# Graph network: dense node layers, edge aggregation, layer norm, three GIN layers

A Trainium2 kernel in raw Bass, and a series of changes to it. Each change is traced through the code, then its result is given.

The kernel is written for each engine separately, and explicit semaphores order all work between engines. A dense pass of 50 steps over 49 pairs of blocks, up to 512 nodes each, runs tanh layers, a layer norm, three further linear layers and a second layer norm, and `sp` stores the results to `g_tab` and `out`. `schedule` puts the preparation parts between dense steps: the check whether the edges are sorted, a conditional sort, the run marks in `keep`, the ranks and the coefficients. Eight phases then pass over 28 blocks of 448 edges, where `pool` gathers rows, `act` scales them or applies functions, `pe` turns and multiplies, `dve` scans sums along runs of equal destination, and `sp` moves state to and from DRAM. `phase_run` overlaps these stages by block lags from -1 upwards, with buffers in pairs chosen by q and some first and last steps unrolled around a `Fori`.

## The inputs

The reference program's inputs, by name, type and shape:

~~~text
x: float32 [50000, 128]
src: int32 [12500]
dst: int32 [12500]
edge_attr_2: float32 [12500, 2]
L0_gnn_W1: float32 [256, 256]
L0_gnn_b1: float32 [256]
L0_gnn_W2: float32 [512, 256]
L0_gnn_b2: float32 [256]
L0_gnn_W3: float32 [512, 128]
L0_gnn_b3: float32 [128]
L1_gnn_Wl: float32 [3, 2, 128]
L1_gnn_bl: float32 [3, 128]
L1_gnn_W: float32 [3, 128, 128]
L1_gnn_b: float32 [3, 128]
~~~

## The kernel

This version passes the check below. Parts that the changes do not touch are left out, as marked.

~~~python
import concourse.bass as bass
from concourse import mybir
from contextlib import ExitStack
N = 50000
E = 12500
D = 128
H = 256
P = 128
DT, DR = 4, 128
DB = DT * DR
PAIRS = (N // DB + 1) // 2
TAIL_T, TAIL_R = 3, 112
ST, SR = 4, 112
SB = ST * SR
EP = -(-E // SB) * SB
BLOCKS = EP // SB
COLS = EP // SR
assert COLS == SR and BLOCKS % 2 == 0
assert (2 * PAIRS - 1) * DB + TAIL_T * TAIL_R == N
PAD_NODE = N + EP
TAB_ROWS = N + EP + 2
ZERO_ROW = EP
CHUNK = EP // 8
INIT_COLS = -(-TAB_ROWS // P)
EPS = 1e-5
SLOPE = 0.01
MAGIC = float(0x5F3759DF)
NEWTON = 3
RSQRT_LINKS = 2 + 3 * NEWTON
LN_LINKS = 3 + RSQRT_LINKS
L1, L2, L3, L4, L5, G1, G2, G3 = range(8)
PHASES = 8
HIDDEN = (L1, L2, L3, L4)
GIN = (G1, G2, G3)
SPLIT = (L2, L3, L4)
PARTS = {"check": 1, "flag": 2, "sort": 3, "runs0": 4, "runs1": 5, "rows": 6, "columns": 7,
         "coefficients": 28}
CHUNKS = 8
SORT_CHUNK = 8 * SR
SORT_CHUNKS = EP // SORT_CHUNK
assert EP % SORT_CHUNK == 0
PLACE = 2.0 ** -14
assert EP < 1 / PLACE
def gnn_kernel(nc, x, x_turned, src, dst, attr_t, w1, b1, w2, b2, w3, b3, wl, bl, wg, bg, out):
    f32, f32r, bf16, i32 = mybir.dt.float32, mybir.dt.float32r, mybir.dt.bfloat16, mybir.dt.int32
    ALU = mybir.AluOpType
    ACT = mybir.ActivationFunctionType
    ctx = ExitStack()
    with ctx:
        def sb(name, shape, dt=f32):
            return ctx.enter_context(nc.sbuf_tensor(name, shape, dt))
        def sem(name):
            return ctx.enter_context(nc.semaphore(name))
        def sems(name):
            return [sem(f"{name}{q}") for q in range(2)]
        def dram(name, shape, dt=f32):
            return nc.dram_tensor(name, shape, dt, kind="Internal").ap()
        def wait(eng, s, count):
            if not (isinstance(count, int) and count <= 0):
                eng.wait_ge(s, count)
# ... lines 61 to 109 left out
        out_idx = [sb(f"out_idx{q}", [SR, ST], i32) for q in range(2)]
        tab_now = [sb(f"tab_now{q}", [SR, 2 * ST, 2]) for q in range(2)]
        violations = sb("violations", [SR, COLS])
        column_of_ones = sb("column_of_ones", [P, 1])
        flag_row = sb("flag_row", [1, COLS])
        flag_f = sb("flag_f", [1, 1])
        flag_i = sb("flag_i", [1, 1], i32)
        rs_a = sb("rs_a", [P, COLS])
        rs_b = sb("rs_b", [P, COLS])
        x_t = [[sb(f"x_t{q}{v}", [P, DB]) for v in range(2)] for q in range(2)]
        h_t = [[sb(f"h_t{q}{v}", [P, 2, DB]) for v in range(2)] for q in range(2)]
        z_t = [sb(f"z_t{q}", [P, DB]) for q in range(2)]
        y_rows = [sb(f"y_rows{q}", [P, DT, D]) for q in range(2)]
        y_t = [sb(f"y_t{q}", [P, DB]) for q in range(2)]
        u_t = [sb(f"u_t{q}", [P, DB]) for q in range(2)]
        g_t = [[sb(f"g_t{q}{v}", [P, DB]) for v in range(2)] for q in range(2)]
        g_rows_pair = [sb(f"g_rows_pair{q}", [P, 2 * DT, D]) for q in range(2)]
        g_rows = [[g_rows_pair[q][:, g * DT:(g + 1) * DT, :] for q in range(2)] for g in range(2)]
        z2_t = [sb(f"z2_t{q}", [P, DB]) for q in range(2)]
        out_rows = [sb(f"out_rows{q}", [P, DT, D]) for q in range(2)]
        stats = sb("stats", [P, 2 * DT, 6])
        mean_var = sb("mean_var", [P, 2 * DT, 2])
        rstd = sb("rstd", [P, 2 * DT])
        ln_a = sb("ln_a", [P, 2 * DT])
        ln_b = sb("ln_b", [P, 2 * DT])
        got = [sb(f"got{q}", [SR, ST, H]) for q in range(2)]
        scaled = [sb(f"scaled{q}", [SR, ST, H]) for q in range(2)]
        state = [sb(f"state{q}", [P, 2, SB]) for q in range(2)]
        res = [u_t[q][:, 0:SB] for q in range(2)]
        agg = [h_t[q][0][:, :, 0:SB] for q in range(2)]
        new = [h_t[q][1][:, :, 0:SB] for q in range(2)]
        state_hi, state_lo, agg_hi, agg_lo = (
            [sb(f"{name}{q}", [P, 2, SB], f32r) for q in range(2)]
            for name in ("state_hi", "state_lo", "agg_hi", "agg_lo"))
        lin = [z_t[q][:, 0:SB] for q in range(2)]
        msg = [y_t[q][:, 0:SB] for q in range(2)]
        attr = [sb(f"attr{q}", [3, SB]) for q in range(2)]
        new_rows = [g_rows_pair[q][:SR, :, :].rearrange("p (j a) f -> p j (a f)", a=2) for q in range(2)]
        mm = [[ctx.enter_context(nc.psum_tensor(f"mm{q}{i}", [P, 512], f32)) for i in range(2)]
              for q in range(2)]
        ga = [ctx.enter_context(nc.psum_tensor(f"ga{i}", [P, 512], f32)) for i in range(2)]
        tr = [ctx.enter_context(nc.psum_tensor(f"tr{i}", [P, 512], f32)) for i in range(2)]
        weights_in = sem("weights_in")
        scratch_in = sem("scratch_in")
        pads_set = sem("pads_set")
        pads_in = sem("pads_in")
        ident_zero, ident_set = sem("ident_zero"), sem("ident_set")
        chunk_in, keep_done = sem("chunk_in"), sem("keep_done")
        rank_done, rank_out = sem("rank_done"), [sem(f"rank_out{q}") for q in range(2)]
        init_set, init_out = sem("init_set"), sem("init_out")
        rows_in, rows_cast = sem("rows_in"), sem("rows_cast")
        cols_t, cols_done = sem("cols_t"), sem("cols_done")
        dve_link = sem("dve_link")
        slot_made, index_made = sem("slot_made"), sem("index_made")
        scattered, tab_got = sems("scattered"), sems("tab_got")
        staged, out_staged = sem("staged"), sem("out_staged")
        tab_read = sem("tab_read")
        coef_made = sem("coef_made")
        pe_left, act_left, dve_left = sem("pe_left"), sem("act_left"), sem("dve_left")
        x_loaded = [sems(f"x_loaded{q}") for q in range(2)]
        violations_made, violations_summed, flag_made = sem("violations_made"), sem("violations_summed"), sem("flag_made")
        flag_summed = sem("flag_summed")
        pre_in, pre_out = sems("pre_in"), sems("pre_out")
        sort_cols_in, sort_chunk_in, sort_chunk_read = sem("sort_cols_in"), sem("sort_chunk_in"), sem("sort_chunk_read")
        sort_iota, sort_link, sort_differences, sort_counted = (
            sem("sort_iota"), sem("sort_link"), sem("sort_differences"), sem("sort_counted"))
        sort_placed, sort_staged, sort_scattered = sem("sort_placed"), sem("sort_staged"), sem("sort_scattered")
        sort_rows_in, sort_cast, sort_stored = sem("sort_rows_in"), sem("sort_cast"), sem("sort_stored")
        layer_mm, h_ready = sem("layer_mm"), sem("h_ready")
        y_mm, z_ready, z_turned, ln1_done = sem("y_mm"), sem("z_ready"), sem("z_turned"), sem("ln1_done")
        y_turned, y_t_ready = sem("y_turned"), sem("y_t_ready")
        g_mm, u_ready, g_ready = sem("g_mm"), sem("u_ready"), sem("g_ready")
# ... lines 182 to 198 left out
        PADS = 4 + 2 + EP // CHUNK + 2
# ... lines 200 to 204 left out
        def if_unsorted(eng):
            eng.wait_ge(flag_made, 1)
            return eng.If(eng.value_load(flag_i[0:1, 0:1]) > 0)
# ... lines 208 to 218 left out
            def alone():
                k = steps.pop(0)
                body(k, k % 2, k // 2)
# ... lines 222 to 227 left out
                    body(2 * i, 0, i)
                    body(2 * i + 1, 1, i)
                del steps[:2 * twos]
            while steps:
                alone()
        class Step:
            def __init__(self, i, par):
                self.i, self.par = i, par
            def block(self, lag):
                par, half = (self.par - lag) % 2, self.i + (self.par - lag) // 2
                b = 2 * half + par
                if isinstance(b, int) and not 0 <= b < BLOCKS:
                    return None
                return b, par, half
        def phase_run(eng, body, more=0):
            peeled = 2
            for s in range(-1, 2 * peeled):
                body(Step(s // 2, s % 2))
            with eng.Fori(peeled, BLOCKS // 2 - 1) as i:
                body(Step(i, 0))
                body(Step(i, 1))
            for s in range(BLOCKS - 2, BLOCKS + 2 + more):
                body(Step(s // 2, s % 2))
        def dma_count(per_block, phase, half):
            before = sum(per_block.get(p, 0) for p in range(phase)) * (BLOCKS // 2)
            return 16 * (before + per_block[phase] * (half + 1))
        GOT = {p: 4 for p in range(PHASES)} | {L1: 1}
        ONCE_L1_G1 = {L1: 1, G1: 1}
        STATE = {L2: 1, L3: 1, L4: 1, L5: 1, G2: 1, G3: 1}
        STATE_OUT = {L1: 1, L2: 1, L3: 1, L4: 1, G1: 1, G2: 1}
        RES = {L5: 1, G3: 1}
        ROWS_OUT = {p: 1 for p in range(G3)}
        GIN_ONCE = {G1: 1, G2: 1, G3: 1}
        def schedule(dense, phase, part):
            k = 0
            for what, upto in PARTS.items():
                dense(k, upto - k)
                k = upto
                part(what)
            dense(k, PAIRS + 1 - k)
            for p in range(PHASES):
                phase(p)
        class Turnstile:
            def __init__(self, eng, mine):
                self.eng, self.mine, self.n = eng, mine, 0
# ... lines 273 to 278 left out
        def _(sp):
# ... lines 280 to 296 left out
            def edges():
                sp.dma_start(row(dst_x[1:1 + E]), row(dst)).then_inc(scratch_in, 16)
                sp.dma_start(row(src_x[0:E]), row(src)).then_inc(scratch_in, 16)
                sp.dma_start(attr_x[0:2, 0:E], attr_t).then_inc(scratch_in, 16)
                sp.wait_ge(pads_set, 5)
                sp.dma_start(row(dst_x[0:1]), slot_i[0:1, 0:1]).then_inc(pads_in, 16)
                sp.dma_start(row(dst_x[1 + E:1 + EP]), dst_chunk[0:1, 0:pad]).then_inc(pads_in, 16)
                sp.dma_start(row(dst_x[1 + EP:2 + EP]), x_dst_idx[0:1, 0:1]).then_inc(pads_in, 16)
                sp.dma_start(row(src_x[E:EP]), src_idx[0:1, 0:pad]).then_inc(pads_in, 16)
                for r in range(2):
                    sp.dma_start(attr_x[r:r + 1, E:EP], ones[0:1, 0:pad]).then_inc(pads_in, 16)
                for c in range(CHUNKS):
                    sp.dma_start(attr_x[2:3, c * CHUNK:(c + 1) * CHUNK], ones[:, :]).then_inc(pads_in, 16)
                for t in h_tab:
                    sp.dma_start(t[EP:EP + P, :], zero_rows[:, :]).then_inc(pads_in, 16)
                sp.wait_ge(scratch_in, 48)
                sp.wait_ge(pads_in, 16 * PADS)
                dst_rows()
                sp.wait_ge(init_set, 1)
                sp.dma_start(node_tab.rearrange("(p c) w -> p c w", p=P),
                             node_init[:, :, :]).then_inc(init_out, 16)
            def dst_rows():
                sp.dma_start(rows_i[:, 0, :], square(dst_x[1:1 + EP])).then_inc(rows_in, 16)
                sp.dma_start(rows_i[:, 1, :], square(dst_x[2:2 + EP])).then_inc(rows_in, 16)
            def put_ranks(c):
                sp.wait_ge(rank_done, c + 1)
                sp.dma_start(row(rank_x[c * CHUNK:(c + 1) * CHUNK]),
                             rank_row[:, c % 2, :]).then_inc(rank_out[c % 2], 16)
            def sort():
                column = lambda a: a.rearrange("(t p) -> p t", p=SR)
                with nc.allow_non_contiguous_dma(reason="the edges' tables by column, once"):
                    for to, of in ((rows_i[:, 0, :], dst_x[1:1 + EP]), (rows_i[:, 1, :], src_x[0:EP]),
                                   (cols_f[:, 0, :], attr_x[0]), (cols_f[:, 1, :], attr_x[1])):
                        sp.dma_start(to, column(of)).then_inc(sort_cols_in, 16)
                for c in range(SORT_CHUNKS):
                    wait(sp, sort_chunk_read, c)
                    at = 1 + c * SORT_CHUNK
                    sp.dma_start(dst_chunk[:, 0:SORT_CHUNK],
                                 row(dst_x[at:at + SORT_CHUNK]).to_broadcast([P, SORT_CHUNK])
                                 ).then_inc(sort_chunk_in, 16)
                sp.wait_ge(sort_scattered, 16 * COLS)
                sp.dma_start(edge_rows, sorted_x.rearrange("(t p) w -> t p w", p=SR)).then_inc(sort_rows_in, 16)
                sp.wait_ge(sort_cast, 1)
                for to, of in ((dst_x[1:1 + EP], rows_i[:, 0, :]), (src_x[0:EP], rows_i[:, 1, :]),
                               (attr_x[0], cols_f[:, 0, :]), (attr_x[1], cols_f[:, 1, :])):
                    sp.dma_start(square(to), of).then_inc(sort_stored, 16)
                sp.wait_ge(sort_stored, 64)
            def part(what):
                if what == "check":
                    edges()
                if what == "sort":
                    with if_unsorted(sp):
                        sort()
                if what.startswith("runs"):
                    at = int(what[-1]) * CHUNKS // 2
                    for c in range(at, at + CHUNKS // 2):
                        wait(sp, keep_done, c)
                        sp.dma_start(dst_chunk[:, :],
                                     row(dst_x[c * CHUNK:(c + 1) * CHUNK + 1]).to_broadcast([P, CHUNK + 1])
                                     ).then_inc(chunk_in, 16)
                        if c > at:
                            put_ranks(c - 1)
                    put_ranks(at + CHUNKS // 2 - 1)
                if what == "rows":
                    dst_rows()
                    sp.dma_start(rows_i[:, 2, :], square(src_x[0:EP])).then_inc(rows_in, 16)
                    for q in range(2):
                        sp.wait_ge(rank_out[q], 16 * CHUNKS // 2)
                    sp.dma_start(rows_f[:, 3, :], square(rank_x[0:EP])).then_inc(rows_in, 16)
            def load_x(k, v):
                for q, tiles, rows in dense_blocks(k):
                    wait(sp, z_ready, 2 * k + q - 3)
                    if tiles == DT:
                        of = x_turned[:, 0:(2 * PAIRS - 1) * DB].rearrange("f (b c) -> b f c", c=DB)[2 * k + q]
                    else:
                        of = x_turned[:, N - tiles * rows:N]
                    sp.dma_start(x_t[q][v][:, 0:tiles * rows], of).then_inc(x_loaded[q][v], 16)
            def dense(first, n):
                def body(k, v, half):
                    if isinstance(k, int) and k == 0:
                        load_x(0, 0)
                        load_x(1, 1)
                        return
                    if not isinstance(k, int) or k < PAIRS - 1:
                        load_x(k + 1, 1 - v)
                    p = k - 1
                    for q, tiles, rows in dense_blocks(p):
                        sp.wait_ge(ln1_done, 2 * p + q + 1)
                        sp.dma_start(dense_view(g_tab[0], p, q, tiles, rows),
                                     y_rows[q][:rows, :tiles, :]).then_inc(y_stored[q], 16)
                    for g in range(2):
                        for q, tiles, rows in dense_blocks(p):
                            sp.wait_ge(g_rows_ready, 4 * p + 2 * g + q + 1)
                            sp.dma_start(dense_view(g_tab[1 + g], p, q, tiles, rows),
                                         g_rows[g][q][:rows, :tiles, :]).then_inc(g_stored[g][q], 16)
                    for q, tiles, rows in dense_blocks(p):
                        sp.wait_ge(ln2_done, 2 * p + q + 1)
                        sp.dma_start(dense_view(out, p, q, tiles, rows),
                                     out_rows[q][:rows, :tiles, :]).then_inc(out_stored[q], 16)
                dense_run(sp, first, n, body)
            def phase(ph):
# ... lines 398 to 401 left out
                def body(s):
                    if at := s.block(-1):
                        b, q, half = at
                        n = n0 + b
                        if ph == G1 and isinstance(b, int) and b < 2:
                            for r in range(2):
                                sp.wait_ge(rows_out[r], dma_count(ROWS_OUT, L5, BLOCKS // 2 - 1))
                        if ph in GIN:
                            wait(sp, turned, n - 1)
                            sp.dma_start(attr[q][:, :], attr_x[:, :].rearrange(
                                "r (b c) -> b r c", c=SB)[b]).then_inc(attr_in[q], 16)
                        if ph == G1:
                            sp.dma_start(scaled[q][:, :, 0:D],
                                         rows_of(b, g_tab[0], N, D)).then_inc(own_in[q], 16)
                        if ph in STATE:
                            if isinstance(b, int) and b < 2:
                                prev = max(p for p in STATE_OUT if p < ph)
                                sp.wait_ge(state_out[q], dma_count(STATE_OUT, prev, BLOCKS // 2 - 1))
                            wait(sp, mm_done, n - 1)
                            parts = 1 if ph in GIN else 2
                            sp.dma_start(state[q][:, 0:parts, :],
                                         state_x[b, :, 0:parts, :]).then_inc(state_in[q], 16)
                        if ph in RES:
                            if isinstance(b, int) and b < 2:
                                sp.wait_ge(res_out[q], dma_count(ONCE_L1_G1, L1 if ph == L5 else G1,
                                                                 BLOCKS // 2 - 1))
                            wait(sp, new_ready, n - 1)
                            sp.dma_start(res[q][:, :], res_x[ph == G3, b]).then_inc(res_in[q], 16)
                    if at := s.block(1):
                        b, q, half = at
                        if ph in ONCE_L1_G1:
                            sp.wait_ge(copied, ((ph == G1) * BLOCKS) + b + 1)
                            sp.dma_start(res_x[ph == G1, b], res[q][:, :]).then_inc(res_out[q], 16)
                        if ph in STATE_OUT:
                            parts = 1 if ph in GIN else 2
                            sp.wait_ge(new_ready, n0 + b + 1)
                            sp.dma_start(state_x[b, :, 0:parts, :],
                                         new[q][:, 0:parts, :]).then_inc(state_out[q], 16)
                    if at := s.block(2):
                        b, q, half = at
                        if ph in ROWS_OUT:
                            sp.wait_ge(rows_ready, n0 + b + 1)
                            if ph in HIDDEN:
                                to = rows_of(b, h_tab[ph % 2], 0, H)
                                sp.dma_start(to, new_rows[q][:, :, :]).then_inc(rows_out[q], 16)
                            else:
                                to = rows_of(b, g_tab[ph - L5], N, D)
                                sp.dma_start(to, new_rows[q][:, :, 0:D]).then_inc(rows_out[q], 16)
# ... lines 450 to 455 left out
        def _(pool):
# ... lines 457 to 460 left out
            pool.memset(slot_i[:, :], -1).then_inc(pads_set, 1)
            pool.memset(dst_chunk[:, :], PAD_NODE).then_inc(pads_set, 1)
            pool.memset(src_idx[:, :], 0).then_inc(pads_set, 1)
            pool.memset(x_dst_idx[:, :], PAD_NODE + 1).then_inc(pads_set, 1)
# ... lines 465 to 484 left out
            def sort():
                pool.iota(sort_iota_i, pattern=[[1, SORT_CHUNK]], base=0, channel_multiplier=0
                          ).then_inc(sort_iota, 1)
                pool.wait_ge(sort_placed, 1)
                rows = tab_now[0][:, :, :].rearrange("p (j a) w -> p j (a w)", a=2)
                def put(b):
                    wait(pool, sort_scattered, 16 * ST * b)
                    pool.tensor_copy(idx_now[0][:, 0:ST], dst_idx[:, bass.ds(ST * b, ST)])
                    pool.tensor_copy(rows, edge_cols[:, bass.ds(ST * b, ST), :]).then_inc(sort_staged, 1)
                    settled(sort_staged, b + 1)
                    for j in range(ST):
                        scatter(sorted_x, idx_now[0][:, j:j + 1], rows[:, j, :], sort_scattered)
                put(0)
                with pool.Fori(1, BLOCKS) as b:
                    put(b)
                pool.wait_ge(sort_scattered, 16 * COLS)
            def part(what):
                if what == "sort":
                    with if_unsorted(pool):
# ... lines 504 to 564 left out
            def phase(ph):
# ... lines 566 to 592 left out
                def body(s):
                    if at := s.block(-1):
                        b, q, half = at
                        if ph in GIN:
                            wait(pool, turned, n0 + b - 1)
                            if ph == G1 and isinstance(b, int) and b < 2:
                                pool.wait_ge(scale_done, G1 * BLOCKS)
                        else:
                            wait(pool, scale_done, n0 + b - 1)
                        pool.tensor_copy(idx_now[q][:, 0:ST], index[:, bass.ds(ST * b, ST)]).then_inc(staged, 1)
                        settled(staged, 2 * BLOCKS + n0 + b + 1)
                        for j in range(ST):
                            gather(got[q][:, j, 0:width], table, idx_now[q][:, j:j + 1], got_in[q])
                    if ph == G3 and (at := s.block(3)):
                        b, q, half = at
                        pool.wait_ge(rows_ready, n0 + b + 1)
                        wait(pool, out_scattered[q], 16 * ST * half)
                        pool.tensor_copy(out_idx[q][:, :], scatter_idx[:, bass.ds(ST * b, ST)]).then_inc(out_staged, 1)
                        pool.wait_ge(out_stored[q], 16 * PAIRS)
                        settled(out_staged, b + 1)
                        for j in range(ST):
                            scatter(out, out_idx[q][:, j:j + 1], new_rows[q][:, j, 0:D], out_scattered[q])
# ... lines 615 to 617 left out
        def _(pe):
            leave = Turnstile(pe, pe_left)
            pe.wait_ge(ident_set, 1)
            pe.wait_ge(weights_in, 160)
            def part(what):
                k = PARTS.get(what) - 1
                if what == "flag":
# ... lines 625 to 649 left out
            def dense(first, n):
                def body(k, v, half):
# ... lines 652 to 689 left out
                    def gin_rows(g):
                        for q, tiles, rows in prev:
# ... lines 692 to 694 left out
                            else:
                                pe.wait_ge(g_rows_ready, 4 * p + 2 * (g - 1) + q + 1)
                            turn_back(tr[q], g_t[q][g % 2], tiles, rows).then_inc(g_turned, 1)
                    gin(0)
                    layer(2)
# ... lines 700 to 714 left out
            def phase(ph):
                n0 = ph * BLOCKS
                def body(s):
                    if at := s.block(0):
                        b, q, half = at
                        n = n0 + b
                        wait(pe, scanned, n)
                        if ph in GIN:
                            pe.wait_ge(attr_in[q], dma_count(GIN_ONCE, ph, half))
# ... lines 724 to 739 left out
                    if at := s.block(1):
# ... lines 741 to 757 left out
                        else:
                            pe.wait_ge(scanned, n + 1)
                            if ph == L1:
                                pe.wait_ge(copied, b + 1)
                                moving, w, k = [res[q][:, :], agg[q][:, 0, :]], w1_s, 2
                            else:
                                pe.wait_ge(state_in[q], dma_count(STATE, ph, half))
                                moving = [state[q][:, 0, :], state[q][:, 1, :], agg[q][:, 0, :], agg[q][:, 1, :]]
                                w, k = (w3_s if ph == L5 else w2_s), 4
                            for i in range(1 if ph == L5 else 2):
                                last = product(mm[q][i], [w[:, r, i * P:(i + 1) * P] for r in range(k)], moving, SB)
                        last.then_inc(mm_done, 1)
                    if at := s.block(2):
                        b, q, half = at
# ... lines 772 to 784 left out
        def _(act):
            leave = Turnstile(act, act_left)
            act.wait_ge(weights_in, 160)
            def part(what):
                if what == "flag":
                    act.wait_ge(violations_summed, 1)
                    act.activation(flag_row[:, :], mm[0][1][0:1, 0:COLS], ACT.Copy,
                                   accum_out=flag_f[:, :]).then_inc(flag_summed, 1)
                    act.wait_ge(flag_summed, 1)
                    act.activation(flag_i[:, :], flag_f[:, :], ACT.Copy).then_inc(flag_made, 1)
                if what == "columns":
                    act.wait_ge(cols_t, 1)
                    act.activation(cols_f[:, :, :].rearrange("p a b -> p (a b)"), mm[0][1][:SR, 0:4 * COLS],
                                   ACT.Copy).then_inc(cols_done, 1)
            def dense(first, n):
                def body(k, v, half):
                    run = not isinstance(k, int) or k < PAIRS
                    fol = not isinstance(k, int) or k > 0
                    mine = dense_blocks(k) if run else []
                    p = k - 1
                    prev = dense_blocks(p) if fol else []
                    def tanh(l, only=(0, 1)):
                        for q, tiles, rows in mine:
                            if q not in only:
                                continue
                            c = tiles * rows
                            act.wait_ge(layer_mm, 8 * k + 2 * l + q + 1)
                            for i in range(2):
                                last = act.activation(h_t[q][l % 2][:, i, 0:c], mm[q][i][:, 0:c], ACT.Tanh,
                                                      bias=(b2_s if l else b1_s)[:, i:i + 1])
                            last.then_inc(h_ready, 1)
                    def linear(g):
                        for q, tiles, rows in prev:
                            c = tiles * rows
                            act.wait_ge(g_mm, 6 * p + 2 * g + q + 1)
                            act.activation(u_t[q][:, 0:c], ga[q][:, 0:c], ACT.Identity,
                                           bias=bg_s[:, g:g + 1]).then_inc(u_ready, 1)
                    def rows_copy(g):
                        for q, tiles, rows in prev:
                            act.wait_ge(g_turned, 4 * p + 2 * g + q + 1)
                            wait(act, g_stored[g][q], 16 * p)
                            act.activation(g_rows[g][q][:rows, :tiles, :].rearrange("p j f -> p (j f)"),
                                           tr[q][:rows, 0:tiles * D], ACT.Copy).then_inc(g_rows_ready, 1)
                    tanh(0)
                    tanh(1, (0,))
                    for q, tiles, rows in prev:
                        act.wait_ge(y_turned, 2 * p + q + 1)
                        act.activation(y_t[q][:, 0:tiles * rows], ga[q][:, 0:tiles * rows],
                                       ACT.Copy).then_inc(y_t_ready, 1)
                    tanh(1, (1,))
                    linear(0)
                    tanh(2)
                    linear(1)
                    rows_copy(0)
                    tanh(3)
                    linear(2)
                    rows_copy(1)
                dense_run(act, first, n, body)
            def phase(ph):
                n0 = ph * BLOCKS
                def body(s):
                    if ph in (L1, G1) and (at := s.block(0)):
                        b, q, half = at
                        act.wait_ge(turned, n0 + b + 1)
                        wait(act, res_out[q], dma_count(ONCE_L1_G1, ph, half - 1))
                        wait(act, mm_done, n0 + b - 1)
                        if ph == G1:
                            wait(act, summed, b - 1)
                        act.activation(res[q][:, :], ga[1][:, 0:SB], ACT.Copy).then_inc(copied, 1)
                    if ph in SPLIT and (at := s.block(0)):
                        b, q, half = at
                        n = n0 + b
                        act.wait_ge(state_in[q], dma_count(STATE, ph, half))
                        wait(act, mm_done, n - 1)
                        act.activation(state_hi[q][:, :, :], state[q][:, :, :], ACT.Copy).then_inc(state_high, 1)
                        act.wait_ge(scanned, n + 1)
                        act.activation(agg_hi[q][:, :, :], agg[q][:, :, :], ACT.Copy).then_inc(agg_high, 1)
                    if ph not in GIN and (at := s.block(-1)):
                        b, q, half = at
                        n = n0 + b
                        act.wait_ge(got_in[q], dma_count(GOT, ph, half))
                        wait(act, turned, n - 1)
                        for j in range(ST):
                            w = D if ph == L1 else H
                            last = act.activation(scaled[q][:, j, 0:w], got[q][:, j, 0:w], ACT.Copy,
                                                  scale=coef[:, bass.ds(ST * b + j, 1)])
                        if ph == L1:
                            last = act.activation(scaled[q][:, :, D:2 * D], got[q][:, :, D:2 * D], ACT.Copy)
                        last.then_inc(scale_done, 1)
                    if ph in GIN and (at := s.block(0)):
                        b, q, half = at
                        act.wait_ge(turned, n0 + b + 1)
                        wait(act, scanned, n0 + b - 1)
                        act.activation(msg[q][:, :], ga[0][:, 0:SB], ACT.Relu).then_inc(scale_done, 1)
                    if at := s.block(1):
                        b, q, half = at
                        n = n0 + b
                        if ph in HIDDEN:
                            act.wait_ge(mm_done, n + 1)
                            wait(act, back_turned, n - 1)
                            if not (ph == L1 and isinstance(b, int) and b < 2):
                                count = (dma_count(STATE_OUT, ph, half - 1))
                                act.wait_ge(state_out[q], count)
                            for i in range(2):
                                last = act.activation(new[q][:, i, :], mm[q][i][:, 0:SB], ACT.Tanh,
                                                      bias=(b1_s if ph == L1 else b2_s)[:, i:i + 1])
                            last.then_inc(new_ready, 1)
                        elif ph in GIN:
                            act.wait_ge(mm_done, n + 1)
                            wait(act, new_ready, n - 1)
                            act.activation(lin[q][:, :], mm[q][0][:, 0:SB], ACT.Identity,
                                           bias=bg_s[:, ph - G1:ph - G1 + 1]).then_inc(lin_done, 1)
# ... lines 897 to 902 left out
        def _(dve):
# ... lines 904 to 916 left out
            def layer_norm(blocks, link_sem, index, done_sem, arrived, free):
# ... lines 918 to 928 left out
                for q, tiles, rows, bank, to in blocks:
                    for j in range(tiles):
                        last = dve.bn_aggr(mean_var[:rows, q * DT + j, :], stats[:rows, q * DT + j, :])
                done(last)
                w = max(q * DT + tiles for q, tiles, *_ in blocks)
                r = max(rows for _, _, rows, *_ in blocks)
                done(dve.tensor_scalar(rs_a[:r, 0:w], mean_var[:r, 0:w, 1], EPS, None, ALU.add))
                rsqrt(rstd[:r, 0:w], rs_a[:r, 0:w], ln_a[:r, 0:w], ln_b[:r, 0:w], done)
                for q, tiles, rows, bank, to in blocks:
                    free(q)
                    for j in range(tiles):
                        c = q * DT + j
                        last = dve.tensor_scalar(to[:rows, j, 0:D], bank[:rows, j * D:(j + 1) * D],
                                                 mean_var[:rows, c, 0:1], rstd[:rows, c:c + 1],
                                                 ALU.subtract, ALU.mult)
                    last.then_inc(done_sem, 1)
            dve.memset(stats[:, :, :], 1.0)
            dve.memset(mean_var[:, :, :], 1.0)
            dve.memset(column_of_ones[:, :], 1.0)
            dve.wait_ge(weights_in, 160)
            dve.tensor_copy(w2_hi[:, :, :], w2_s[:, :, :]).then_inc(w2_high_made, 1)
            dve.wait_ge(w2_high_made, 1)
            dve.tensor_tensor(out=w2_lo[:, :, :], in0=w2_s[:, :, :], in1=w2_hi[:, :, :].bitcast(f32),
                              op=ALU.subtract).then_inc(w2_split, 1)
            def runs(c):
                dve.wait_ge(chunk_in, 16 * (c + 1))
                at = slice(c * CHUNK, (c + 1) * CHUNK)
                dve.tensor_tensor(out=keep[:, at], in0=dst_chunk[:, 1:CHUNK + 1], in1=dst_chunk[:, 0:CHUNK],
                                  op=ALU.is_equal).then_inc(keep_done, 1)
                dve.wait_ge(keep_done, c + 1)
                if c >= 2:
                    dve.wait_ge(rank_out[c % 2], 16 * (c // 2))
                if c:
                    dve.wait_ge(rank_done, c)
                before = rank_row[:, (c - 1) % 2, CHUNK - 1:CHUNK] if c else 0.0
                dve.tensor_tensor_scan(rank_row[:, c % 2, :], keep[0:1, at], ones[:, :], before,
                                       ALU.mult, ALU.add).then_inc(rank_done, 1)
            def sort():
# ... lines 967 to 982 left out
                for c in range(SORT_CHUNKS):
                    dve.wait_ge(sort_chunk_in, 16 * (c + 1))
                    dve.tensor_copy(sort_dst, dst_chunk[:SR, 0:SORT_CHUNK]).then_inc(sort_chunk_read, 1)
                    link(dve.tensor_scalar(bound, own_place, -PLACE * SORT_CHUNK * c, None, ALU.add))
                    dve.wait_ge(sort_chunk_read, c + 1)
# ... lines 988 to 1008 left out
            dst_c, next_c, src_c, rank_c = (cols_f[:, i, :] for i in range(4))
            def part(what):
                if what == "check":
                    dve.wait_ge(slot_made, 2)
                    link(dve.tensor_copy(init_f[:, :], init_i[:, :]))
                    dve.memset(node_init[:, :, 1], 0.0)
                    dve.tensor_copy(node_init[:, :, 0], init_f[:, 0:1].to_broadcast([P, INIT_COLS])).then_inc(init_set, 1)
                    dve.wait_ge(rows_in, 32)
                    link(dve.tensor_copy(rows_f[:, 0:2, :], rows_i[:, 0:2, :]))
# ... lines 1018 to 1058 left out
                def body(k, v, half):
                    run = not isinstance(k, int) or k < PAIRS
                    fol = not isinstance(k, int) or k > 0
                    mine = dense_blocks(k) if run else []
                    p = k - 1
                    prev = dense_blocks(p) if fol else []
                    for g in range(3):
                        for q, tiles, rows in prev:
                            c = tiles * rows
                            dve.wait_ge(u_ready, 6 * p + 2 * g + q + 1)
                            dve.scalar_tensor_tensor(out=g_t[q][g % 2][:, 0:c], in0=u_t[q][:, 0:c], scalar=SLOPE,
                                                     in1=u_t[q][:, 0:c], op0=ALU.mult, op1=ALU.max).then_inc(g_ready, 1)
                            if g == 2:
                                dve.wait_ge(g_ready, 6 * p + 2 * g + q + 1)
                                dve.tensor_tensor(out=z2_t[q][:, 0:c], in0=g_t[q][0][:, 0:c], in1=y_t[q][:, 0:c],
                                                  op=ALU.add).then_inc(z2_ready, 1)
                    for q, tiles, rows in mine:
                        c = tiles * rows
                        dve.wait_ge(y_mm, 2 * k + q + 1)
                        dve.scalar_tensor_tensor(out=z_t[q][:, 0:c], in0=mm[q][0][:, 0:c], scalar=b3_s[:, 0:1],
                                                 in1=x_t[q][v][:, 0:c], op0=ALU.add, op1=ALU.add).then_inc(z_ready, 1)
                    if mine:
                        layer_norm([(q, t, r, ga[q], y_rows[q]) for q, t, r in mine], ln1_link, k, ln1_done,
                                   lambda q: dve.wait_ge(z_turned, 2 * k + q + 1),
                                   lambda q: wait(dve, y_stored[q], 16 * k))
                    if prev:
                        layer_norm([(q, t, r, tr[q], out_rows[q]) for q, t, r in prev], ln2_link, p, ln2_done,
                                   lambda q: dve.wait_ge(z2_turned, 2 * p + q + 1),
                                   lambda q: wait(dve, out_stored[q], 16 * p))
                dense_run(dve, first, n, body)
            def phase(ph):
                n0 = ph * BLOCKS
                def body(s):
                    if at := s.block(0):
# ... lines 1093 to 1096 left out
                        else:
                            dve.wait_ge(turned, n + 1)
                        wait(dve, mm_done, n - 1)
                        wait(dve, scanned, n)
                        for i in range(2 if L1 < ph <= L5 else 1):
                            last = dve.tensor_tensor_scan(
                                agg[q][:, i, :], keep[:, bass.ds(SB * b, SB)],
                                msg[q][:, :] if ph in GIN else ga[i][:, 0:SB],
                                agg[1 - q][:, i, SB - 1:SB], ALU.mult, ALU.add)
                        last.then_inc(scanned, 1)
                        if ph in SPLIT:
                            m = n - L2 * BLOCKS
                            dve.wait_ge(state_high, m + 1)
                            dve.tensor_tensor(out=state_lo[q][:, :, :], in0=state[q][:, :, :], in1=state_hi[q][:, :, :].bitcast(f32),
                                              op=ALU.subtract).then_inc(low_made, 1)
                            dve.wait_ge(agg_high, m + 1)
                            dve.tensor_tensor(out=agg_lo[q][:, :, :], in0=agg[q][:, :, :],
                                              in1=agg_hi[q][:, :, :].bitcast(f32), op=ALU.subtract
                                              ).then_inc(low_made, 1)
                        if ph in GIN:
                            dve.wait_ge(scanned, n + 1)
                            if ph == G1:
                                dve.wait_ge(copied, BLOCKS + b + 1)
                            else:
                                dve.wait_ge(state_in[q], dma_count(STATE, ph, half))
                            own = res[q][:, :] if ph == G1 else state[q][:, 0, :]
                            dve.tensor_tensor(out=agg[q][:, 1, :], in0=agg[q][:, 0, :], in1=own,
                                              op=ALU.add).then_inc(summed, 1)
                    if at := s.block(1):
                        b, q, half = at
                        n = n0 + b
                        if ph == L5:
                            dve.wait_ge(mm_done, n + 1)
                            dve.wait_ge(res_in[q], dma_count(RES, ph, half))
                            wait(dve, back_turned, n - 1)
# ... lines 1132 to 1187 left out
def kernel(x, src, dst, edge_attr_2, L0_gnn_W1, L0_gnn_b1, L0_gnn_W2, L0_gnn_b2, L0_gnn_W3, L0_gnn_b3,
# ... lines 1189 to 1200 left out
    for name, a in given.items():
        a = np.ascontiguousarray(a)
        arrays[f"in_{name}"] = a
        args.append(nc.dram_tensor(f"in_{name}", a.shape, mb.dt.from_np(a.dtype), kind="ExternalInput").ap())
    args.append(nc.dram_tensor("out_x", (TAB_ROWS, D), mb.dt.float32, kind="ExternalOutput").ap())
# ... lines 1206 to 1209 left out
~~~

## The check

Each version is built for the chip and then run in the instruction-level simulator with its race detector on. The run must end, and the outputs must be finite and agree with the reference within bounds. A version can fail by a data race (a PSUM bank conflict among them), a semaphore race, a deadlock, NaN or inf, wrong values, a read of memory that it has not written, or a refusal by the build. The simulator fills memory that was never written with NaN and refuses most reads of bytes that still belong to an earlier tile.

## Change 1, to the kernel above

~~~diff
--- before.py
+++ after.py
@@ -240,7 +240,7 @@
                     return None
                 return b, par, half
         def phase_run(eng, body, more=0):
-            peeled = 2
+            peeled = 2 + more
             for s in range(-1, 2 * peeled):
                 body(Step(s // 2, s % 2))
             with eng.Fori(peeled, BLOCKS // 2 - 1) as i:
@@ -318,6 +318,11 @@
             def dst_rows():
                 sp.dma_start(rows_i[:, 0, :], square(dst_x[1:1 + EP])).then_inc(rows_in, 16)
                 sp.dma_start(rows_i[:, 1, :], square(dst_x[2:2 + EP])).then_inc(rows_in, 16)
+            def load_chunk(c):
+                wait(sp, keep_done, c)
+                sp.dma_start(dst_chunk[:, :],
+                             row(dst_x[c * CHUNK:(c + 1) * CHUNK + 1]).to_broadcast([P, CHUNK + 1])
+                             ).then_inc(chunk_in, 16)
             def put_ranks(c):
                 sp.wait_ge(rank_done, c + 1)
                 sp.dma_start(row(rank_x[c * CHUNK:(c + 1) * CHUNK]),
@@ -328,11 +333,11 @@
                     for to, of in ((rows_i[:, 0, :], dst_x[1:1 + EP]), (rows_i[:, 1, :], src_x[0:EP]),
                                    (cols_f[:, 0, :], attr_x[0]), (cols_f[:, 1, :], attr_x[1])):
                         sp.dma_start(to, column(of)).then_inc(sort_cols_in, 16)
-                for c in range(SORT_CHUNKS):
+                for c in range(CHUNKS):
                     wait(sp, sort_chunk_read, c)
-                    at = 1 + c * SORT_CHUNK
-                    sp.dma_start(dst_chunk[:, 0:SORT_CHUNK],
-                                 row(dst_x[at:at + SORT_CHUNK]).to_broadcast([P, SORT_CHUNK])
+                    at = 1 + c * CHUNK
+                    sp.dma_start(dst_chunk[:, 0:CHUNK],
+                                 row(dst_x[at:at + CHUNK]).to_broadcast([P, CHUNK])
                                  ).then_inc(sort_chunk_in, 16)
                 sp.wait_ge(sort_scattered, 16 * COLS)
                 sp.dma_start(edge_rows, sorted_x.rearrange("(t p) w -> t p w", p=SR)).then_inc(sort_rows_in, 16)
@@ -348,15 +353,12 @@
                     with if_unsorted(sp):
                         sort()
                 if what.startswith("runs"):
-                    at = int(what[-1]) * CHUNKS // 2
-                    for c in range(at, at + CHUNKS // 2):
-                        wait(sp, keep_done, c)
-                        sp.dma_start(dst_chunk[:, :],
-                                     row(dst_x[c * CHUNK:(c + 1) * CHUNK + 1]).to_broadcast([P, CHUNK + 1])
-                                     ).then_inc(chunk_in, 16)
-                        if c > at:
-                            put_ranks(c - 1)
-                    put_ranks(at + CHUNKS // 2 - 1)
+                    c = int(what[4:])
+                    if c == 0:
+                        load_chunk(0)
+                    if c + 1 < CHUNKS:
+                        load_chunk(c + 1)
+                    put_ranks(c)
                 if what == "rows":
                     dst_rows()
                     sp.dma_start(rows_i[:, 2, :], square(src_x[0:EP])).then_inc(rows_in, 16)
~~~

The change sets phase_run's peeled to 2 + more, makes sort on sp load dst_chunk in CHUNKS pieces of CHUNK edges, and has each runs part on sp handle the chunk its name gives, through load_chunk and put_ranks. Two things are to be checked: whether sort's loads match dve's chunk count and width, and whether the runs parts supply every chunk_in and rank_out count awaited.

`sort` on `sp` now raises `sort_chunk_in` by 8 × 16 = 128, in pieces of 1568 edges. In `dve`'s `sort` the loop is still `range(SORT_CHUNKS)`, 14 pieces of 896, and at c = 8 it waits for 144. That is a fault, but `sp` enters `sort` only under `if_unsorted(sp)`. Sorted edges skip it; the runs parts have no such condition.

`PARTS` names only `runs0` and `runs1`. In `runs0`, `sp` issues `load_chunk(0)`, `load_chunk(1)` and `put_ranks(0)`, so `chunk_in` reaches 32. `load_chunk(2)` stands in `runs1`, behind dense step 4. The removed lines held `sp` in `runs0` for `rank_done` 4, before the stores that give `dve`'s step 4 its `y_stored` 64, so `dve` does `runs(0)` to `runs(3)` before that step.

`runs(2)` waits for `chunk_in` 48, and `dve` stops. `sp` enters step 4, p = 3, and waits for `g_rows_ready` 13, rows copied from a `g_t` that `dve` fills in its step 4. The later `ln2_done` 7 is also `dve`'s. Each waits for the other.

Verdict: it deadlocks.

Result: the version deadlocked.

~~~text
DeadlockException: Deadlock detected!
simulate(): machine quiescent with 16 timeline(s) still parked — deadlock:
  Core 0: SP waits for ACT, ACT waits for PE, PE waits for DVE, DVE waits for SP.
  The program has branches, so an instruction said to be still to come may never run.
  Core 0: SP is stuck at I-200 (DMACopy, kernel.py:392): g_rows_ready (Sem168) is 12 and must be >= 13. ACT I-7909 (Activation, kernel.py:828) would add 1, but comes 3 instructions after I-7904, where ACT is stuck; 47 more instructions would add to it.
  Core 0: ACT is stuck at I-7904 (Activation, kernel.py:822): g_mm (Sem164) is 20 and must be >= 21. PE I-3894 (Matmult, kernel.py:650) would add 1, but PE is stuck at it; 69 more instructions would add to it.
[cut]
~~~

## Change 2, to the kernel above

~~~diff
--- before.py
+++ after.py
@@ -122,7 +122,8 @@
         y_rows = [sb(f"y_rows{q}", [P, DT, D]) for q in range(2)]
         y_t = [sb(f"y_t{q}", [P, DB]) for q in range(2)]
         u_t = [sb(f"u_t{q}", [P, DB]) for q in range(2)]
-        g_t = [[sb(f"g_t{q}{v}", [P, DB]) for v in range(2)] for q in range(2)]
+        g_pair = [sb(f"g_pair{q}", [P, 2, DB]) for q in range(2)]
+        g_t = [[g_pair[q][:, v, :] for v in range(2)] for q in range(2)]
         g_rows_pair = [sb(f"g_rows_pair{q}", [P, 2 * DT, D]) for q in range(2)]
         g_rows = [[g_rows_pair[q][:, g * DT:(g + 1) * DT, :] for q in range(2)] for g in range(2)]
         z2_t = [sb(f"z2_t{q}", [P, DB]) for q in range(2)]
~~~

The change replaces the two separate g_t buffers of each q with two views, g_pair[q][:, v, :], of one buffer of shape [P, 2, DB]. Two things are to be checked: whether the two views of g_pair cover disjoint bytes with the size and layout of the old buffers, and whether every use of g_t, turn_back's included, accepts a view in place of a tensor.

`g_pair[q]` has 2 × 512 fp32 elements per partition, 4096 bytes. View 0 covers bytes 0 to 2047 and view 1 bytes 2048 to 4095, so they are disjoint, and the two pairs take the same 8192 bytes as four buffers of 2048. Within a partition each view is one contiguous run of 512 elements at a 4-byte multiple. Its dim 0 steps one row of `g_pair[q]`, which the Trainium skill's SBUF page requires of an operand. Accesses `[:, 0:c]` have c = tiles × rows, at most 512, and stay inside their view.

`dve` writes `g_t[q][g % 2][:, 0:c]` after `u_ready` and, for g = 2, reads `g_t[q][0][:, 0:c]` after its wait on `g_ready`. `pe` hands `g_t[q][g % 2]` to `turn_back`. A view keeps the two dims P and DB and takes the same subscripts. The kernel already subscripts views as buffers: `res[q][:, :]` is a slice of `u_t`, and `g_rows[g][q][:rows, :tiles, :]` a slice of `g_rows_pair` that is even rearranged. No wait or increment names the storage, so each access keeps its ordering line.

Verdict: it passes the check.

Result: the version passed the check.

## Change 3, to the kernel above

~~~diff
--- before.py
+++ after.py
@@ -851,14 +851,6 @@
                         if ph == G1:
                             wait(act, summed, b - 1)
                         act.activation(res[q][:, :], ga[1][:, 0:SB], ACT.Copy).then_inc(copied, 1)
-                    if ph in SPLIT and (at := s.block(0)):
-                        b, q, half = at
-                        n = n0 + b
-                        act.wait_ge(state_in[q], dma_count(STATE, ph, half))
-                        wait(act, mm_done, n - 1)
-                        act.activation(state_hi[q][:, :, :], state[q][:, :, :], ACT.Copy).then_inc(state_high, 1)
-                        act.wait_ge(scanned, n + 1)
-                        act.activation(agg_hi[q][:, :, :], agg[q][:, :, :], ACT.Copy).then_inc(agg_high, 1)
                     if ph not in GIN and (at := s.block(-1)):
                         b, q, half = at
                         n = n0 + b
~~~

The change removes from act's phase the SPLIT branch, which copies state into state_hi and agg into agg_hi and increments state_high and agg_high. Two things are to be checked: whether dve's waits on state_high and agg_high in the SPLIT phases reach their counts, and whether state_hi and agg_hi are written before the subtractions into state_lo and agg_lo read them.

`dve`'s phase body enters `if ph in SPLIT` for L2, L3 and L4 and runs `dve.wait_ge(state_high, m + 1)` with `m = n - L2 * BLOCKS`. At L2, block 0, n = 28, m = 0 and the count wanted is 1. The only printed lines that raise `state_high` and `agg_high` are the two `act.activation` calls that the diff removes, so both stay at 0 against waits that would climb to 84.

The scan of block 0 has been issued before that wait and brings `scanned` to 29; `dve` then goes no further. `pe` needs `wait(pe, scanned, n)` with n = 30 to begin block 2, so `turned` stops. `act` waits on `turned` with n - 1 before scaling further blocks, so `scale_done` stops, and `pool` waits on `scale_done` before it gathers again. Nothing left can raise `state_high`, and the run cannot end.

`state_hi` and `agg_hi` also lose their only printed writer, so the subtractions into `state_lo` and `agg_lo` would read unwritten memory. Each stands behind a wait that never passes, so the deadlock is met first.

Verdict: it deadlocks.

Result: the version deadlocked.

~~~text
DeadlockException: Deadlock detected!
simulate(): machine quiescent with 42 timeline(s) still parked — deadlock:
  core 0 I-12976: parked on SemWait { wait: SyncWait { sync_type: semaphore, id: 201, ant_name: Some("state_high"), wait_mode: sem_ge_imm, wait_value: Some(1), wait_reg: None }, receive_overhead_ns: 7 }
  core 0 I-12978: parked on DeviceAcquire { device: Engine { engine: DVE, component: WAIT_STAGE }, role: OTHER, parts: DeviceParts { mask: 65535, mode: 0 } }
  core 0 I-12981: parked on DeviceAcquire { device: Engine { engine: DVE, component: WAIT_STAGE }, role: OTHER, parts: DeviceParts { mask: 65535, mode: 0 } }
  core 0 I-15003: parked on SemWait { wait: SyncWait { sync_type: semaphore, id: 193, ant_name: Some("scale_done"), wait_mode: sem_ge_reg, wait_value: None, wait_reg: Some("Pool_tmp_2220") }, receive_overhead_ns: 8 }
[cut]
~~~
